# A change to a kernel

A Trainium2 kernel in raw Bass. Each change is traced through the code before it is run; then its result is given, and at the end why.

## The inputs

From the reference program:

~~~python
kernel_name = 'mk_gnn_resnorm_d1_gnn_r32_d9e19a'
~~~

The reference program's inputs, by name, type and shape:

~~~text
x: float32 [3125, 128]
src: int32 [50000]
dst: int32 [50000]
L0_gnn_q1_w: float32 [128, 256]
L0_gnn_q1_b: float32 [256]
L0_gnn_k1_w: float32 [128, 256]
L0_gnn_k1_b: float32 [256]
L0_gnn_v1_w: float32 [128, 256]
L0_gnn_v1_b: float32 [256]
L0_gnn_s1_w: float32 [128, 128]
L0_gnn_s1_b: float32 [128]
L0_gnn_q2_w: float32 [128, 256]
L0_gnn_q2_b: float32 [256]
L0_gnn_k2_w: float32 [128, 256]
L0_gnn_k2_b: float32 [256]
L0_gnn_v2_w: float32 [128, 256]
L0_gnn_v2_b: float32 [256]
L0_gnn_s2_w: float32 [128, 128]
L0_gnn_s2_b: float32 [128]
L0_gnn_lin1_w: float32 [128, 128]
L0_gnn_lin1_b: float32 [128]
L0_gnn_lin2_w: float32 [128, 128]
L0_gnn_lin2_b: float32 [128]
~~~

## The kernel

This version passes the check below. Parts that the changes do not touch are left out, as marked.

~~~python
import concourse.bass as bass
import numpy as np
from concourse import mybir
from concourse.alu_op_type import AluOpType as ALU
from contextlib import ExitStack
P = 128
NODES, EDGES, F, HEADS = 3125, 50000, 128, 2
CHUNKS = -(-EDGES // P)
BINS = -(-NODES // P)
SLOTS = BINS * P
PAD_NODE = SLOTS - 1
FULL = EDGES // P
TAIL = EDGES - FULL * P
CT = -(-CHUNKS // P)
SIZES = (26, 38) + 6 * (48,) + (40, 24)
STARTS = tuple(int(n) for n in np.cumsum((0,) + SIZES))
NBLK, BLK, STEPS = len(SIZES), max(SIZES), STARTS[-1]
RING = 98
UN = 4
BC = 8
GQ = 8
S_SLOTS = 9
DVE_EVERY = 8
TAIL_SLOTS = 24
NB = 3
G = 4
BR = G * HEADS + 2
ENDS = 65
MASK_TILE = 12
PE_AHEAD = 1
T_AHEAD = 2
LATE_ROWS, LATE_DST, LATE_MASKS = 1, 6, 7
NGR = -(-BINS // G)
C1 = F + 1
CW = HEADS * C1
ROW_SETS = -(-NBLK // G)
BIG = 1e30
EPS_LN = 1e-5
FAR = -1e4
BLOCK_OF = tuple(j for j in range(NBLK) for _ in range(SIZES[j]))
assert CHUNKS + BINS - 1 <= STEPS and STEPS % BC == 0
assert LATE_ROWS + 2 * (ROW_SETS - 1) < LATE_DST and LATE_MASKS + T_AHEAD + 2 <= MASK_TILE
assert LATE_MASKS + 1 + BINS <= SIZES[0] + S_SLOTS
def group(g):
    k = min(G, BINS - g * G)
    return g * G, k, k * P
def program(nc, A, out):
    f32, i32, bf16 = mybir.dt.float32, mybir.dt.int32, mybir.dt.bfloat16
    ACT = mybir.ActivationFunctionType
    AX = mybir.AxisListType.X
    x_d, src_d, dst_d = A["x"], A["src"], A["dst"]
    h_d = nc.dram_tensor("h_rows", (SLOTS, F), f32, kind="Internal").ap()
    dl_d = nc.dram_tensor("local_dst_rows", (STEPS, P), bf16, kind="Internal").ap()
    ctx = ExitStack()
    with ctx:
        def sb(name, shape, dt=f32):
            return ctx.enter_context(nc.sbuf_tensor(name, shape, dt))
        def sem(name):
            return ctx.enter_context(nc.semaphore(name))
        x_rows = sb("x_rows", [P, BINS, F])
        xT = sb("xT", [P, SLOTS])
        gathered = sb("gathered", [P, RING, C1])
        table = sb("table", [P, BINS, 3, CW], bf16)
        acc = sb("acc", [P, BINS, CW])
        def lender(whole):
            used = [0]
            def lend(shape, dt=f32):
                n = int(np.prod(shape))
                w = n // 2 if dt == bf16 else n
                v = whole[:, used[0]:used[0] + w]
                used[0] += w
                v = v if dt == f32 else v.bitcast(dt)
                if len(shape) == 2:
                    v = v.rearrange("p (a b) -> p a b", a=shape[0])
                if len(shape) == 3:
                    v = v.rearrange("p (a b c) -> p a b c", a=shape[0], b=shape[1])
                return v
            return lend
        tmp = lender(acc[:, :, :].rearrange("p t c -> p (t c)"))
        src_i = tmp([CT, P], i32)
        dst_i = tmp([CT, P], i32)
        src_f = tmp([CT, P])
        dst_f = tmp([CT, P])
        before = tmp([CT, STEPS])
# ... lines 85 to 107 left out
        tmp = lender(gathered[:, :, :].rearrange("p s c -> p (s c)"))
        u_n = [tmp([G * HEADS, C1]) for _ in range(2)]
        uT = [tmp([HEADS, G * P]) for _ in range(2)]
        den = tmp([NGR, G * HEADS])
# ... lines 112 to 121 left out
        chunk128 = sb("chunk128", [P, CT])
        key = sb("key", [P, CT])
        keyprev = sb("keyprev", [P, CT])
        part128 = sb("part128", [P, 1])
        src_e = sb("src_e", [P, STEPS], i32)
        ndl_e = sb("ndl_e", [P, STEPS])
        bin_i = sb("bin_i", [1, STEPS], i32)
        link = sb("link", [2, STEPS + 1])
        linkneg = sb("linkneg", [2, STEPS + 1])
        carry_f = sb("carry_f", [2, STEPS])
        carry_b = sb("carry_b", [2, STEPS])
        seg_f = sb("seg_f", [BLK, NBLK, P], bf16)
        seg_b = sb("seg_b", [BLK, NBLK, P], bf16)
        in_last = sb("in_last", [BLK, NBLK, P], bf16)
        in_first = sb("in_first", [BLK, NBLK, P], bf16)
        first_hot = sb("first_hot", [P, NBLK])
        ident = sb("ident", [P, P])
        ones = sb("ones", [2, P])
        col_f = sb("col_f", [P, P])
        col_b = sb("col_b", [P, P], bf16)
        ncol_b = sb("ncol_b", [P, P], bf16)
        part_f = sb("part_f", [P, 1])
        wv = sb("wv", [P, 2, HEADS * F])
        wskip = sb("wskip", [P, 2, F])
        bq = sb("bq", [P, 2, HEADS])
        bk = sb("bk", [P, 2, HEADS])
        bias_rows = sb("bias_rows", [BR, 2, G * F])
        ratio = sb("ratio", [BR, 2, P])
        qk = sb("qk", [P, 2, CW])
        bias3 = sb("bias3", [65, 2, CW], bf16)
        ones_b = sb("ones_b", [65, P], bf16)
        dl_bc = sb("dl_bc", [P, 2, BC * P], bf16)
        hot_t = sb("hot_t", [P, 2, UN, P], bf16)
        apart = sb("apart", [P, UN, P], bf16)
        whot = sb("whot", [P, UN, HEADS, P])
        junk = sb("junk", [P, UN, HEADS, C1])
        alpha = sb("alpha", [P, 2, HEADS, BLK])
        below = sb("below", [P, 2, HEADS, BLK])
        a_row = sb("a_row", [BLK, HEADS, P])
        a_end = sb("a_end", [BLK, 4, P])
        m_end = sb("m_end", [BLK, 4])
        run_f = sb("run_f", [2, BLK + 1])
        run_b = sb("run_b", [2, BLK + 1])
        link_m = sb("link_m", [2, 2, BLK])
        link_c = sb("link_c", [BLK, 4])
        max_f = sb("max_f", [BLK, HEADS, P])
        max_b = sb("max_b", [BLK, HEADS, P])
        max_s = sb("max_s", [BLK, HEADS, P])
        a_off = sb("a_off", [BLK, HEADS, P])
        drop = sb("drop", [2, 2])
        shrink = sb("shrink", [2, 1])
        shrink_d = sb("shrink_d", [2, 2])
        shrink_1 = sb("shrink_1", [P, 2])
        factor = sb("factor", [P, 2])
        left = sb("left", [P, 2, CW])
        ps = ctx.enter_context(nc.psum_tensor("ps", [P, 8, 512], f32))
        bank_t = [ps[:, i, :] for i in (0, 1, 2)]
        bank_u = [ps[:, i, :] for i in (3, 4, 5)]
        bank_s, bank_r = ps[:, 6, :], ps[:, 7, :]
# ... lines 181 to 185 left out
        SEMS = """pads_set consts_set edges_in x_in weights_in dve_step ident_ready sel_ready prep_mm
        prep_copied rb_ready first_mm masks_ready ones_set weights_tp weights_tp_copied wk_bias
        bq_ready qk_mm qk_ready bias_ready hot_t_ready t_ready alpha_ready apart_act apart_dve whot_ready
        u_ready u_added row_tp row_ready ends_ready m_end_ready m_end_tp link_m_ready link_tp drop_ready
        shrink_ready shrink_d_ready factor_mm off_ready off_tp below_ready scan_step acc_clear
        x_tp xT_ready un_ready node_step uT_tp uT_act uT_dve projected rows_read h_tp hT_ready
        t_mm part1 left_ready part2 part3 var_ready std_ready y_ready y_out""".split()
        S = {n: sem(n) for n in SEMS}
        got = [sem(f"got{k}") for k in range(GQ)]
        h_saved = [sem(f"h_saved{k}") for k in range(2)]
        rows_out = [sem(f"rows_out{k}") for k in range(ROW_SETS)]
        dl_in = [sem(f"dl_in{k}") for k in range(2)]
        banks = [bank_s, bank_r]
        block = ctx.enter_context(nc.Block())
        N_EDGE_DMA = 6 + CT
        N_WEIGHT_DMA = 2 * (5 + 2 + G + 2)
        PREP = 3 + ROW_SETS
        NAMES = [("q1", "q2"), ("k1", "k2"), ("v1", "v2"), ("s1", "s2"), ("lin1", "lin2")]
        AHEAD = {"ACT": 2, "DVE": 3}
        SCAN_LINKS = 9
        def chain(eng, s, base=0):
            n = [0]
            def link_(ins):
                n[0] += 1
                ins.then_inc(s, 1)
                eng.wait_ge(s, base + n[0])
            link_.n = n
            return link_
        def rev(t):
            return t[:, ::-1]
        def bins_of(etype, step):
            _, v = nc.values_load_multi_w_load_instructions(
                bin_i[0:1, step:step + UN], engines=[etype], min_val=0, max_val=BINS - 1,
                skip_runtime_bounds_check_because="a step's bin is step - chunk, within 0..24 by the staircase")
            return v
        def slots():
            t = c = 0
            while c < STEPS:
                j = next((j for j in range(NBLK) if 0 <= t - STARTS[j + 1] < S_SLOTS), None)
                k = max((j for j in range(NBLK) if STARTS[j + 1] + S_SLOTS <= t), default=None)
                n = 0
                if k is not None:
                    since, width = t - STARTS[k + 1] - S_SLOTS + 1, (SIZES + (TAIL_SLOTS,))[k + 1]
                    n = min(STARTS[k] + SIZES[k] * since // width, STARTS[k + 1]) - c
                yield (t if t < STEPS else None), ((j, t - STARTS[j + 1]) if j is not None else None), range(c, c + n)
                t, c = t + 1, c + n
        by_dve = [False] * STEPS
        for a, _, cs in slots():
            for c in cs:
                by_dve[c] = a is None or c % DVE_EVERY == 1
        def made(l, c, dve):
            return l * by_dve.count(dve) + by_dve[:c + 1].count(dve)
        @block.sync
        def _(sp):
            sp.wait_ge(S["pads_set"], 4)
            three = (CT - 1) * P
            for d, t in ((dst_d, dst_i), (src_d, src_i)):
                sp.dma_start(t[:, 0:CT - 1, :],
                             d[0:three * P].rearrange("(t p e) -> p t e", p=P, e=P)).then_inc(S["edges_in"], 16)
                sp.dma_start(t[0:FULL - three, CT - 1, :],
                             d[three * P:FULL * P].rearrange("(p e) -> p e", e=P)).then_inc(S["edges_in"], 16)
                sp.dma_start(t[FULL - three:FULL - three + 1, CT - 1, 0:TAIL],
                             d[FULL * P:EDGES].rearrange("(p e) -> p e", p=1)).then_inc(S["edges_in"], 16)
            with nc.allow_non_contiguous_dma(reason="one value of each chunk"):
                lastcol = dst_d[0:FULL * P].rearrange("(c e) -> c e", e=P)[:, P - 1:P]
                sp.dma_start(prev_i[1:P, 0:1], lastcol[0:P - 1, :]).then_inc(S["edges_in"], 16)
                for t in range(1, CT):
                    n = min(P, CHUNKS - t * P)
                    sp.dma_start(prev_i[0:n, t:t + 1],
                                 lastcol[t * P - 1:t * P - 1 + n, :]).then_inc(S["edges_in"], 16)
            sp.dma_start(x_rows[:, 0:BINS - 1, :],
                         x_d[0:(BINS - 1) * P, :].rearrange("(t p) f -> p t f", p=P)).then_inc(S["x_in"], 16)
            sp.dma_start(x_rows[0:NODES - (BINS - 1) * P, BINS - 1, :],
                         x_d[(BINS - 1) * P:NODES, :]).then_inc(S["x_in"], 16)
            def store_rows(w):
                sp.wait_ge(S["rb_ready"], w + 1)
                for j in range(G * w, min(G * (w + 1), NBLK)):
                    sp.dma_start(dl_d[STARTS[j]:STARTS[j + 1], :], dl_rb[0:SIZES[j], j, :]).then_inc(rows_out[w], 16)
            store_rows(0)
            dl_flat = dl_d.rearrange("(o s) e -> o (s e)", o=1)
            per_layer = STEPS // BC
            for l in range(2):
                for q in range(per_layer):
                    n = l * per_layer + q
                    if l == 0 and q == 2:
                        for w in range(1, ROW_SETS):
                            store_rows(w)
                    if n >= 2:
                        sp.wait_ge(S["hot_t_ready"], (n - 1) * (BC // UN))
                    w = BLOCK_OF[(q + 1) * BC - 1] // G
                    if l == 0 and (q == 0 or w != BLOCK_OF[q * BC - 1] // G):
                        sp.wait_ge(rows_out[w], 16 * len(range(G * w, min(G * (w + 1), NBLK))))
                    sp.dma_start(dl_bc[:, n % 2, :],
                                 dl_flat[:, q * BC * P:(q + 1) * BC * P].to_broadcast([P, BC * P])
                                 ).then_inc(dl_in[n % 2], 16)
                if l == 0:
                    for g in range(NGR):
                        t0, k, _ = group(g)
                        sp.wait_ge(S["rows_read"], g + 1)
                        sp.dma_start(h_d.rearrange("(t p) f -> p t f", p=P)[:, t0:t0 + k, :],
                                     h_out[g % 2][:, 0:k, :]).then_inc(h_saved[g % 2], 16)
            for g in range(NGR):
                t0, k, _ = group(g)
                sp.wait_ge(S["y_ready"], g + 1)
                if t0 + k < BINS:
                    sp.dma_start(out[t0 * P:(t0 + k) * P, :].rearrange("(t p) f -> p t f", p=P),
                                 x_rows[:, t0:t0 + k, :]).then_inc(S["y_out"], 16)
                else:
                    assert k == 1
                    sp.dma_start(out[t0 * P:NODES, :], x_rows[0:NODES - t0 * P, t0, :]).then_inc(S["y_out"], 16)
            sp.wait_ge(S["y_out"], 16 * NGR)
        @block.gpsimd
        def _(pool):
            nc.gpsimd.memset(dst_i[:, CT - 1, :], PAD_NODE).then_inc(S["pads_set"], 1)
            nc.gpsimd.memset(src_i[:, CT - 1, :], 0).then_inc(S["pads_set"], 1)
            nc.gpsimd.memset(prev_i[:, 0:1], 0)
            nc.gpsimd.memset(prev_i[:, 1:CT], PAD_NODE).then_inc(S["pads_set"], 1)
            nc.gpsimd.memset(x_rows[:, BINS - 1, :], 0.0).then_inc(S["pads_set"], 1)
            nc.gpsimd.memset(bias_rows[:, :, :], 0.0).then_inc(S["pads_set"], 1)
            nc.gpsimd.memset(ratio[:, :, :], 1.0)
            nc.gpsimd.memset(ends[:, :, :], 0.0)
            def iota(t, step, n, base_step):
                return nc.gpsimd.iota(t, [[step, n]], base=0, channel_multiplier=base_step,
                                      allow_small_or_imprecise_dtypes=True)
            iota(chunk_f[:, :], P, CT, 1)
            iota(chunk128[:, :], P * P, CT, P)
            iota(step_f, 1, STEPS, 0)
            iota(step128, P, STEPS, 0)
            iota(part128[:, :], 0, 1, P)
            iota(col_f[:, :], 1, P, 0)
            iota(part_f[:, :], 0, 1, 1).then_inc(S["consts_set"], 1)
            nc.gpsimd.memset(gathered[:, :, F:C1], 1.0).then_inc(S["ones_set"], 1)
            pool.wait_ge(S["prep_copied"], 1)
            for l, rows in enumerate((x_d, h_d)):
                if l == 1:
                    for k in range(2):
                        pool.wait_ge(h_saved[k], 16 * len(range(k, NGR, 2)))
                    nc.gpsimd.memset(gathered[:, :, F:C1], 1.0).then_inc(S["ones_set"], 1)
                for t in range(STEPS):
                    n = l * STEPS + t
                    if t >= RING:
                        pool.wait_ge(S["u_ready"], n - RING + 1)
                    if n >= GQ:
                        pool.wait_ge(got[n % GQ], 16 * (n // GQ))
                    nc.gpsimd.indirect_dma_start(
                        out=gathered[:, t % RING, 0:F], out_offset=None, in_=rows[:, :],
                        in_offset=bass.IndirectOffsetOnAxis(ap=src_e[:, t:t + 1], axis=0),
                    ).then_inc(got[n % GQ], 16)
        @block.scalar
        def _(act):
            for l in range(2):
                for n, t in enumerate((wq, wk, wv, wskip, wlin)):
                    act.dma_start(t[:, l, :], A[f"L0_gnn_{NAMES[n][l]}_w"][:, :]).then_inc(S["weights_in"], 16)
            act.wait_ge(S["pads_set"], 5)
            with nc.allow_non_contiguous_dma(reason="biases as columns"):
                for l in range(2):
                    def bias(n):
                        return A[f"L0_gnn_{NAMES[n][l]}_b"]
                    for n, t in enumerate((bq, bk)):
                        act.dma_start(t[:, l, :], bias(n).rearrange("(h k) -> k h", h=HEADS)).then_inc(S["weights_in"], 16)
                    for t in range(G):
                        act.dma_start(bias_rows[HEADS * t:HEADS * (t + 1), l, t * F:(t + 1) * F],
                                      bias(2).rearrange("(h k) -> h k", h=HEADS)).then_inc(S["weights_in"], 16)
                    for n in (3, 4):
                        act.dma_start(bias_rows[BR - 5 + n:BR - 4 + n, l, :].rearrange("o (t k) -> o t k", t=G),
                                      bias(n).rearrange("(o a k) -> o a k", o=1, a=1).to_broadcast([1, G, F])
                                      ).then_inc(S["weights_in"], 16)
            for m in range(4):
                act.wait_ge(S["weights_tp"], m + 1)
                nc.scalar.copy(wqT[:, m, :], bank_t[m % 2][:, 0:F])
                nc.scalar.copy(wkT[:, m, 0:F], bank_t[m % 2][:, F:2 * F]).then_inc(S["weights_tp_copied"], 1)
            def row_set(w):
                act.wait_ge(S["prep_copied"], w + 3)
                nc.scalar.copy(dl_rb[:, G * w:min(G * (w + 1), NBLK), :],
                               dl_r[:, G * w:min(G * (w + 1), NBLK), :]).then_inc(S["rb_ready"], 1)
            row_set(0)
            for m in range(4):
                l, h = divmod(m, 2)
                act.wait_ge(S["qk_mm"], m + 1)
                nc.scalar.mul(qk[:, l, h * C1:(h + 1) * C1], bank_u[m % 2][:, 0:C1], F ** -0.5)
                nc.scalar.mul(qk_bias[:, l, h * C1:(h + 1) * C1], bank_u[m % 2][:, 256:256 + C1],
                              F ** -0.5).then_inc(S["qk_ready"], 1)
            for g in range(NGR):
                t0, k, w = group(g)
                act.wait_ge(S["x_tp"], g + 1)
                nc.scalar.copy(xT[:, t0 * P:t0 * P + w], bank_x[g % 2][:, 0:w]).then_inc(S["xT_ready"], 1)
            def split(l, k):
                n = l * BINS + k
                if k < BINS:
                    if l == 0 and k == MASK_TILE:
                        act.wait_ge(S["masks_ready"], 1)
                        for w in range(ROW_SETS):
                            act.wait_ge(rows_out[w], 16 * len(range(G * w, min(G * (w + 1), NBLK))))
                    if l == 1 and k == MASK_TILE:
                        for i in range(2):
                            act.wait_ge(h_saved[i], 16 * len(range(i, NGR, 2)))
                    act.wait_ge(S["t_mm"], n + 1)
                    nc.scalar.copy(table[:, k, 0, :], bank_u[n % NB][:, 0:CW]).then_inc(S["part1"], 1)
                if k >= 1:
                    act.wait_ge(S["left_ready"], n)
                    nc.scalar.copy(table[:, k - 1, 1, :], left[:, (n - 1) % 2, :]).then_inc(S["part2"], 1)
            def scan(l, j, piece):
                s, r = l * NBLK + j, SIZES[j]
                if piece == 0:
                    act.wait_ge(S["row_tp"], s + 1)
                    nc.scalar.copy(a_row[0:r, :, :].rearrange("p h e -> p (h e)"),
                                   bank_s[0:r, 0:2 * P]).then_inc(S["row_ready"], 1)
                if piece == 4:
                    act.wait_ge(S["drop_ready"], s + 1)
                    nc.scalar.activation(shrink[:, :], drop[:, 1:2], ACT.Exp,
                                         scale=-1.0).then_inc(S["shrink_ready"], 1)
                if piece == 8:
                    act.wait_ge(S["off_tp"], s + 1)
                    nc.scalar.copy(below[:, j % 2, :, 0:r], bank_s[:, 256:256 + 2 * r].rearrange("p (h e) -> p h e", h=HEADS)
                                   ).then_inc(S["below_ready"], 1)
            def far_apart(l, c):
                if l * STEPS + c >= UN:
                    act.wait_ge(S["whot_ready"], l * STEPS + c - UN + 1)
                nc.scalar.activation(apart[:, c % UN, :], col_b[:, :], ACT.Square,
                                     bias=ndl_e[:, c:c + 1]).then_inc(S["apart_act"], 1)
            def weigh(l, c):
                n, j = l * STEPS + c, BLOCK_OF[c]
                if c == STARTS[j]:
                    act.wait_ge(S["below_ready"], l * NBLK + j + 1)
                if by_dve[c]:
                    act.wait_ge(S["apart_dve"], made(l, c, True))
                else:
                    act.wait_ge(S["apart_act"], made(l, c, False))
                if n >= UN:
                    act.wait_ge(S["u_ready"], n - UN + 1)
                for h in range(HEADS):
                    o = c - STARTS[j]
                    last = nc.scalar.activation(whot[:, c % UN, h, :], apart[:, c % UN, :], ACT.Exp, scale=FAR,
                                                bias=below[:, j % 2, h, o:o + 1])
                last.then_inc(S["whot_ready"], 1)
            for l in range(2):
                for k in range(T_AHEAD + 1):
                    split(l, k)
                for a, s, cs in slots():
                    if l == 0:
                        for w in range(1, ROW_SETS):
                            if a == LATE_ROWS + 2 * w - 1:
                                row_set(w)
                    if a is not None and a + T_AHEAD + 1 <= BINS:
                        split(l, a + T_AHEAD + 1)
                    if s is not None:
                        scan(l, *s)
                    for c in cs:
                        for k in range(c + AHEAD["ACT"] if c else 0, min(c + AHEAD["ACT"] + 1, STEPS)):
                            if not by_dve[k]:
                                far_apart(l, k)
                        weigh(l, c)
                for g in range(NGR + 3):
                    if g < NGR:
                        t0, k, w = group(g)
                        m = l * NGR + g
                        act.wait_ge(S["uT_tp"], m + 1)
                        if g >= 2:
                            act.wait_ge(S["projected"], m - 1)
                        nc.scalar.copy(ratio[0:k * HEADS, g % 2, :], bank_w[0:k * HEADS, g % 2 * P:(g % 2 + 1) * P])
                        nc.scalar.copy(uT[g % 2][:, 0, 0:w], bank_x[g % 2][:, 0:w]).then_inc(S["uT_act"], 1)
                    if l == 0 and 2 <= g < NGR + 2:
                        q = g - 2
                        t0, k, w = group(q)
                        act.wait_ge(S["h_tp"], q + 1)
                        nc.scalar.copy(xT[:, t0 * P:t0 * P + w], bank_b[:, 0:w]).then_inc(S["hT_ready"], 1)
                    if l == 1 and 2 <= g < NGR + 2:
                        t0, k, _ = group(g - 2)
                        act.wait_ge(S["var_ready"], g - 1)
                        nc.scalar.activation(std[:, t0:t0 + k], vare[:, t0:t0 + k], ACT.Sqrt).then_inc(S["std_ready"], 1)
        @block.tensor
        def _(pe):
            PE = mybir.EngineType.PE
            pe.wait_ge(S["sel_ready"], 1)
            def prepare(r):
# ... lines 461 to 463 left out
                if r in (0, 1, PREP - 1):
                    src = {0: src_f, 1: ends}.get(r, dst_f)
                    for t in range(CT):
                        last = nc.tensor.matmul(b[0:ENDS if r == 1 else P, 0:STEPS], src[:, t, :], sel[:, t, :],
                                                start=(t == 0), stop=(t == CT - 1))
                else:
                    for j in range(G * (r - 2), min(G * (r - 1), NBLK)):
                        for t in range(CT):
                            last = nc.tensor.matmul(b[0:SIZES[j], (j % G) * P:(j % G + 1) * P],
                                                    sel[:, t, STARTS[j]:STARTS[j + 1]], dst_f[:, t, :],
                                                    start=(t == 0), stop=(t == CT - 1))
                last.then_inc(S["prep_mm"], 1)
            def x_tiles(g):
                t0, k, w = group(g)
                if g >= 2:
                    pe.wait_ge(S["xT_ready"], g - 1)
                for t in range(k):
                    last = nc.tensor.transpose(bank_x[g % 2][:, t * P:(t + 1) * P], x_rows[:, t0 + t, :], ident[:, :])
                last.then_inc(S["x_tp"], 1)
# ... lines 483 to 495 left out
            for m in range(4):
                l, h = divmod(m, 2)
                pe.wait_ge(S["weights_tp_copied"], m + 1)
                if m >= 2:
                    pe.wait_ge(S["qk_ready"], m - 1)
                nc.tensor.matmul(bank_u[m % 2][:, 0:C1], wqT[:, m, :], wkT[:, m, :], start=True, stop=True)
                pe.wait_ge(S["bq_ready"], m + 1)
                nc.tensor.matmul(bank_u[m % 2][:, 256:256 + C1], bq_wide, wkT[:, m, :],
                                 start=True, stop=True).then_inc(S["qk_mm"], 1)
            pe.wait_ge(S["x_in"], 32)
            for g in range(NGR):
                x_tiles(g)
            def late_prepare(a):
                for w in range(1, ROW_SETS):
                    if a == LATE_ROWS + 2 * (w - 1):
                        prepare(2 + w)
                if a == LATE_DST - 1:
                    prepare(PREP - 1)
                if a == LATE_MASKS:
                    pe.wait_ge(S["prep_copied"], PREP)
                    nc.tensor.matmul(bank_r[:, 0:STEPS], ones[0:1, :], firsts[0:1], start=True, stop=True
                                     ).then_inc(S["first_mm"], 1)
            def make_t(l, k):
                n = l * BINS + k
                if l == 0 and k == 0:
                    pe.wait_ge(S["qk_ready"], 4)
                    pe.wait_ge(S["bias_ready"], 1)
                if k % G == 0:
                    pe.wait_ge(S[("xT_ready", "hT_ready")[l]], k // G + 1)
                if k == 0 and l == 1:
                    pe.wait_ge(S["rows_read"], NGR)
                    pe.wait_ge(S["hT_ready"], NGR)
                if n >= NB:
                    pe.wait_ge(S["left_ready"], n - NB + 1)
                nc.tensor.matmul(bank_u[n % NB][:, 0:CW], xT[:, k * P:(k + 1) * P], qk[:, l, :], start=True, stop=False)
                nc.tensor.matmul(bank_u[n % NB][:, 0:CW], ones_b[:, :], bias3[:, l, :],
                                 start=False, stop=True).then_inc(S["t_mm"], 1)
            def step_t(l, t, b):
                n = l * STEPS + t
                if t % UN == 0:
                    pe.wait_ge(S["hot_t_ready"], n // UN + 1)
                if n >= NB:
                    pe.wait_ge(S["alpha_ready"], n - NB + 1)
                for part in range(3):
                    last = nc.tensor.matmul(bank_t[n % NB][:, 0:CW], hot_t[:, n // UN % 2, t % UN, :],
                                            table[:, bass.ds(b, 1), part, :].rearrange("p o c -> p (o c)"),
                                            start=(part == 0), stop=(part == 2))
                last.then_inc(S["t_ready"], 1)
            def step_u(l, c):
                n = l * STEPS + c
                if n >= NB:
                    pe.wait_ge(S["u_added"], n - NB + 1)
                pe.wait_ge(S["whot_ready"], n + 1)
                for h in range(HEADS):
                    last = nc.tensor.matmul(bank_u[n % NB][:, h * C1:(h + 1) * C1], whot[:, c % UN, h, :],
                                            gathered[:, c % RING, :], start=True, stop=True)
                last.then_inc(S["u_ready"], 1)
            def scan(l, j, piece):
                s, r = l * NBLK + j, SIZES[j]
                if piece == 0:
                    pe.wait_ge(S["alpha_ready"], l * STEPS + STARTS[j + 1])
                    for h in range(HEADS):
                        last = nc.tensor.transpose(bank_s[0:r, h * P:(h + 1) * P], alpha[:, j % 2, h, 0:r], ident[:, :])
                    last.then_inc(S["row_tp"], 1)
                if piece == 2:
                    pe.wait_ge(S["m_end_ready"], s + 1)
                    for n in range(2):
                        last = nc.tensor.transpose(bank_r[0:2, n * 64:n * 64 + r], m_end[0:r, 2 * n:2 * n + 2],
                                                   ident[0:r, 0:r])
                    last.then_inc(S["m_end_tp"], 1)
                if piece == 4:
                    pe.wait_ge(S["link_m_ready"], s + 1)
                    for n in range(2):
                        last = nc.tensor.transpose(bank_r[0:r, 256 + 2 * n:258 + 2 * n], link_m[:, n, 0:r],
                                                   ident[0:2, 0:2])
                    last.then_inc(S["link_tp"], 1)
                if piece == 6:
                    pe.wait_ge(S["shrink_d_ready"], s + 1)
                    nc.tensor.matmul(bank_r[:, 300:302], ones[:, :], shrink_d[:, :],
                                     start=True, stop=True).then_inc(S["factor_mm"], 1)
                if piece == 7:
                    pe.wait_ge(S["off_ready"], s + 1)
                    for h in range(HEADS):
                        last = nc.tensor.transpose(bank_s[:, 256 + h * r:256 + (h + 1) * r], a_off[0:r, h, :],
                                                   ident[0:r, 0:r])
                    last.then_inc(S["off_tp"], 1)
# ... lines 582 to 644 left out
        def _(dve):
            DVE = mybir.EngineType.DVE
            V = nc.vector
# ... lines 648 to 651 left out
            for k in (0, 32, 64):
                V.memset(ones_b[k:k + 1, :], 1.0)
            V.tensor_scalar(ident[:, :], col_f[:, :], part_f[:, 0:1], None, ALU.is_equal).then_inc(S["ident_ready"], 1)
            dve.wait_ge(S["edges_in"], 16 * N_EDGE_DMA)
            V.tensor_scalar(lastbin_i[:, :], dst_i[:, :, P - 1], 7, None, ALU.arith_shift_right)
# ... lines 657 to 681 left out
            def copied(r, ins):
                ins.then_inc(S["prep_copied"], 1)
# ... lines 684 to 692 left out
            def row_set(w):
                dve.wait_ge(S["prep_mm"], w + 3)
                for j in range(G * w, min(G * (w + 1), NBLK)):
                    last = V.tensor_scalar(dl_r[0:SIZES[j], j, :],
                                           banks[w % 2][0:SIZES[j], (j % G) * P:(j % G + 1) * P],
                                           part128[0:SIZES[j], 0:1], float(STARTS[j] * P), ALU.subtract, ALU.subtract)
                copied(2 + w, last)
# ... lines 700 to 712 left out
            def split(l, k):
                n = l * BINS + k
                if k < BINS:
                    dve.wait_ge(S["part1"], n + 1)
                    if n >= 2:
                        dve.wait_ge(S["part3"], n - 1)
                    V.tensor_tensor(left[:, n % 2, :], bank_u[n % NB][:, 0:CW], table[:, k, 0, :],
                                    ALU.subtract).then_inc(S["left_ready"], 1)
                if k >= 1:
                    dve.wait_ge(S["part2"], n)
                    V.tensor_tensor(table[:, k - 1, 2, :], left[:, (n - 1) % 2, :], table[:, k - 1, 1, :],
                                    ALU.subtract).then_inc(S["part3"], 1)
            def penalty(o, i):
                return V.tensor_scalar(o, i, 1.0, BIG, ALU.subtract, ALU.mult)
            def masks():
                V.tensor_tensor(same[:, :, 0:P - 1], dl_r[:, :, 1:P], dl_r[:, :, 0:P - 1], ALU.is_equal)
                V.tensor_tensor(in_last[:, :, :], dl_r, dl_r[:, :, P - 1:P].to_broadcast([BLK, NBLK, P]), ALU.is_equal)
                V.tensor_tensor(in_first[:, :, :], dl_r, dl_r[:, :, 0:1].to_broadcast([BLK, NBLK, P]), ALU.is_equal)
                V.tensor_tensor(link[:, 1:STEPS], lasts[:, 0:STEPS - 1], firsts[:, 1:STEPS], ALU.is_equal)
                step(V.tensor_tensor(single, firsts, lasts, ALU.is_equal))
                penalty(seg_f[:, :, 1:P], same[:, :, 0:P - 1])
                penalty(seg_b[:, :, 1:P], same[:, :, P - 2::-1])
# ... lines 735 to 741 left out
            def first_hots():
                dve.wait_ge(S["first_mm"], 1)
                for j in range(NBLK):
                    last = V.tensor_scalar(first_hot[:, j:j + 1], bank_r[:, STARTS[j]:STARTS[j] + 1], part_f[:, 0:1], None,
                                           ALU.is_equal)
                last.then_inc(S["masks_ready"], 1)
            def late_prepare(a):
                for w in range(1, ROW_SETS):
                    if a == LATE_ROWS + 2 * w - 1:
                        row_set(w)
                if a == LATE_DST:
                    dve.wait_ge(S["prep_mm"], PREP)
                    copied(PREP - 1, V.tensor_tensor(ndl_e[:, :], step128, banks[(PREP - 1) % 2][:, 0:STEPS],
                                                     ALU.subtract))
                if a == LATE_MASKS:
                    dve.wait_ge(S["prep_copied"], PREP)
                    masks()
                if a == LATE_MASKS + 1:
                    first_hots()
            def one_hot_t(q):
                n = q // (BC // UN)
                part = q % (BC // UN)
                if part == 0:
                    dve.wait_ge(dl_in[n % 2], 16 * (n // 2 + 1))
                V.tensor_scalar(hot_t[:, q % 2, :, :].rearrange("p k e -> p (k e)"),
                                dl_bc[:, n % 2, part * UN * P:(part + 1) * UN * P], part_f[:, 0:1], None,
                                ALU.is_equal).then_inc(S["hot_t_ready"], 1)
            def step_alpha(l, t):
                n, j = l * STEPS + t, BLOCK_OF[t]
                if n >= UN:
                    dve.wait_ge(S["alpha_ready"], n - UN + 1)
                dve.wait_ge(got[n % GQ], 16 * (n // GQ + 1))
                dve.wait_ge(S["t_ready"], n + 1)
                for h in range(HEADS):
                    last = V.scalar_tensor_tensor(
                        out=junk[:, t % UN, h, :], in0=bank_t[n % NB][:, h * C1:(h + 1) * C1], scalar=1.0,
                        in1=gathered[:, t % RING, :], op0=ALU.mult, op1=ALU.mult,
                        accum_out=alpha[:, j % 2, h, t - STARTS[j]:t - STARTS[j] + 1])
                last.then_inc(S["alpha_ready"], 1)
            def far_apart(l, c):
                n = l * STEPS + c
                if n >= UN:
                    dve.wait_ge(S["whot_ready"], n - UN + 1)
                V.tensor_scalar(apart[:, c % UN, :], ncol_b[:, :], ndl_e[:, c:c + 1], None,
                                ALU.not_equal).then_inc(S["apart_dve"], 1)
            def step_add(l, c, b):
                n = l * STEPS + c
                if n >= 1:
                    dve.wait_ge(S["u_added"], n)
                dve.wait_ge(S["u_ready"], n + 1)
                bin_acc = acc[:, bass.ds(b, 1), :].rearrange("p o c -> p (o c)")
                V.tensor_tensor(bin_acc, bank_u[n % NB][:, 0:CW], bin_acc, ALU.add).then_inc(S["u_added"], 1)
            def scan(l, j, piece):
                s = l * NBLK + j
                ln = chain(dve, S["scan_step"], s * SCAN_LINKS + {1: 0, 3: 1, 5: 4, 6: 6, 7: 7}.get(piece, 0))
                p0, r = STARTS[j], SIZES[j]
                if piece == 1:
                    dve.wait_ge(S["row_ready"], s + 1)
                    for n, mask in enumerate((in_last, in_first)):
                        last = V.tensor_tensor(a_end[0:r, 2 * n:2 * n + 2, :], a_row[0:r, :, :],
                                               mask[0:r, j:j + 1, :].to_broadcast([r, HEADS, P]), ALU.add)
                    ln(last)
                    V.tensor_reduce(m_end[0:r, :], a_end[0:r, :, :], AX, ALU.max).then_inc(S["m_end_ready"], 1)
                if piece == 3:
                    dve.wait_ge(S["m_end_tp"], s + 1)
                    V.tensor_tensor_scan(run_f[:, 1:r + 1], carry_f[:, p0:p0 + r], bank_r[0:2, 0:r],
                                         run_f[:, 0:1], ALU.add, ALU.max)
                    ln(V.tensor_tensor_scan(rev(run_b[:, BLK - r:BLK]), carry_b[:, STEPS - p0 - r:STEPS - p0],
                                            rev(bank_r[0:2, 64:64 + r]),
                                            -BIG, ALU.add, ALU.max))
                    V.tensor_tensor(link_m[:, 0, 0:r], run_f[:, 0:r], linkneg[:, p0:p0 + r], ALU.add)
                    V.tensor_tensor(link_m[:, 1, 0:r], run_b[:, BLK - r + 1:BLK + 1], linkneg[:, p0 + 1:p0 + r + 1],
                                    ALU.add).then_inc(S["link_m_ready"], 1)
                    ln(V.scalar_tensor_tensor(out=drop[:, 0:1], in0=run_b[:, BLK - r:BLK - r + 1], scalar=run_f[:, 0:1],
                                              in1=run_f[:, 0:1], op0=ALU.max, op1=ALU.subtract))
                    V.tensor_tensor(drop[:, 1:2], drop[:, 0:1], link[:, p0:p0 + 1], ALU.mult).then_inc(S["drop_ready"], 1)
                    ln(V.tensor_copy(run_f[:, 0:1], run_f[:, r:r + 1]))
                if piece == 5:
                    dve.wait_ge(S["link_tp"], s + 1)
                    ln(V.tensor_copy(link_c[0:r, :], bank_r[0:r, 256:260]))
                    dve.wait_ge(S["shrink_ready"], s + 1)
                    V.tensor_scalar(shrink_d[:, :], ident[0:2, 0:2], shrink[:, 0:1], None,
                                    ALU.mult).then_inc(S["shrink_d_ready"], 1)
                    for h in range(HEADS):
                        V.tensor_tensor_scan(max_f[0:r, h, :], seg_f[0:r, j, :], a_row[0:r, h, :],
                                             link_c[0:r, h:h + 1], ALU.add, ALU.max)
                        last = V.tensor_tensor_scan(rev(max_b[0:r, h, :]), seg_b[0:r, j, :], rev(a_row[0:r, h, :]),
                                                    link_c[0:r, 2 + h:3 + h], ALU.add, ALU.max)
                    last.then_inc(S["scan_step"], 1)
                if piece == 6:
                    dve.wait_ge(S["scan_step"], s * SCAN_LINKS + 6)
                    ln(V.tensor_tensor(max_s[0:r, :, :], max_f[0:r, :, :], max_b[0:r, :, :], ALU.max))
                    V.tensor_tensor(a_off[0:r, :, :], a_row[0:r, :, :], max_s[0:r, :, :], ALU.subtract
                                    ).then_inc(S["off_ready"], 1)
                if piece == 7:
                    dve.wait_ge(S["factor_mm"], s + 1)
                    ln(V.tensor_scalar(shrink_1[:, :], bank_r[:, 300:302], 1.0, None, ALU.subtract))
                    V.tensor_scalar(factor[:, :], shrink_1[:, :], first_hot[:, j:j + 1], 1.0,
                                    ALU.mult, ALU.add).then_inc(S["scan_step"], 1)
            def rescale(l, j, b):
                s = l * NBLK + j
                dve.wait_ge(S["scan_step"], (s + 1) * SCAN_LINKS)
                if s > 0:
                    dve.wait_ge(S["u_added"], l * STEPS + STARTS[j])
                for h in range(HEADS):
                    o = acc[:, bass.ds(b, 1), h * C1:(h + 1) * C1].rearrange("p o c -> p (o c)")
                    last = V.tensor_scalar(o, o, factor[:, h:h + 1], None, ALU.mult)
                last.then_inc(S["ends_ready"], 1)
                dve.wait_ge(S["ends_ready"], s + 1)
            step(V.memset(run_f[:, 0:1], -BIG))
            for l in range(2):
                if l == 1:
                    step(V.memset(run_f[:, 0:1], -BIG))
                for k in range(T_AHEAD + 1):
                    split(l, k)
                dve.wait_ge(S["ones_set"], l + 1)
                q0 = l * (STEPS // UN)
                one_hot_t(q0)
                for a, s, cs in slots():
                    if l == 0:
                        late_prepare(a)
                    if a is not None:
                        if a + T_AHEAD + 1 <= BINS:
                            split(l, a + T_AHEAD + 1)
                        if 0 <= a - LATE_MASKS - 1 < BINS:
                            V.memset(acc[:, a - LATE_MASKS - 1, :], 0.0).then_inc(S["acc_clear"], 1)
                        if a % UN == 1 and a // UN + 1 < STEPS // UN:
                            one_hot_t(q0 + a // UN + 1)
                        step_alpha(l, a)
                    if s is not None:
                        scan(l, *s)
                    for c in cs:
                        if c == 0:
                            dve.wait_ge(S["acc_clear"], (l + 1) * BINS)
                        else:
                            step_add(l, c - 1, b[(c - 1) % UN])
                        for k in range(c + AHEAD["DVE"] if c else 0, min(c + AHEAD["DVE"] + 1, STEPS)):
                            if by_dve[k]:
                                far_apart(l, k)
                        if c % UN == 0:
                            b = bins_of(DVE, c)
                        if c in STARTS:
                            rescale(l, BLOCK_OF[c], b[c % UN])
                step_add(l, STEPS - 1, b[UN - 1])
                dve.wait_ge(S["u_added"], (l + 1) * STEPS)
                def normalise(g):
                    t0, k, _ = group(g)
                    m = l * NGR + g
                    sums = acc[:, t0:t0 + k, :].rearrange("p t (h c) -> p (t h) c", h=HEADS)
                    d, r = den[:, g, 0:2 * k], rden[:, g, 0:2 * k]
                    if g >= 2:
# ... lines 893 to 896 left out
                    V.tensor_tensor(u_n[g % 2][:, 0:2 * k, :], sums,
                                    r.rearrange("p (t o) -> p t o", o=1).to_broadcast([P, 2 * k, C1]),
                                    ALU.mult).then_inc(S["un_ready"], 1)
                normalise(0)
# ... lines 901 to 940 left out
_INS = ["x", "src", "dst"] + [f"L0_gnn_{n}_{k}" for n in ("q1", "k1", "v1", "s1", "q2", "k2", "v2", "s2", "lin1", "lin2")
                              for k in ("w", "b")]
def kernel(**inputs):
# ... lines 944 to 949 left out
    for name in _INS:
        a = _np.ascontiguousarray(inputs[name])
        arrays[f"in_{name}"] = a
        args[name] = nc.dram_tensor(f"in_{name}", a.shape, _mybir.dt.from_np(a.dtype), kind="ExternalInput").ap()
    out = nc.dram_tensor("out", (NODES, F), _mybir.dt.float32, kind="ExternalOutput").ap()
# ... lines 955 to 958 left out
~~~

## The check

Each version is built for the chip and then run in the instruction-level simulator with its race detector on. The run must end, and the outputs must be finite and agree with the reference within bounds. A version can fail by a data race, a semaphore race, a deadlock, NaN or inf, wrong values, a read of memory that it has not written, or a refusal by the build. The simulator fills memory that was never written with NaN and refuses most reads of bytes that still belong to an earlier tile.

## Change 1, to the kernel above

~~~diff
--- before.py
+++ after.py
@@ -19,7 +19,7 @@
 UN = 4
 BC = 8
 GQ = 8
-S_SLOTS = 9
+S_SLOTS = 8
 DVE_EVERY = 8
 TAIL_SLOTS = 24
 NB = 3
~~~

### Trace

1. The single hunk changes `S_SLOTS` from 9 to 8. It touches two asserts' inputs and the generator `slots()`. Through that generator it touches the scan schedule on ACT, DVE and PE, the edge schedule `cs`, and `by_dve`. No buffer shape, PSUM bank or semaphore is altered directly.

2. Does an assert stop the build? BINS = ceil(3125/128) = 25, CHUNKS = ceil(50000/128) = 391, and STEPS = 26+38+288+40+24 = 416. The only assert that names the constant is `LATE_MASKS + 1 + BINS <= SIZES[0] + S_SLOTS`: 7+1+25 = 33 against 26+8 = 34. It holds, with one to spare. None of the other asserts reads `S_SLOTS`.

3. Run `slots()` by hand. The scan part is `0 <= t - STARTS[j + 1] < S_SLOTS`, yielding `(j, t - STARTS[j + 1])`. For block 0, STARTS[1] = 26, so t = 26 to 33 yield pieces 0 to 7. At t = 34 the difference is 8, which is not below 8, so `s` is None. For a middle block, j = 4, STARTS[5] = 26+38+144 = 208, and t = 208 to 215 again yield 0 to 7. For the last, STARTS[10] = 416, and t = 416 to 423 yield 0 to 7. Piece number 8 is yielded for no block.

4. The edge part begins when `STARTS[j + 1] + S_SLOTS <= t`. At t = 34, since = 34-26-8+1 = 1, width = 38 and 26*1//38 = 0, so `cs` is empty. At t = 35, 26*2//38 = 1 and c = 0 is scheduled. For the last block, 24 tail slots from t = 424 bring c to 416, so the generator terminates during the build.

5. Which pieces do the engines need? The printed DVE bodies use 1, 3, 5, 6, 7, and PE uses 0, 2, 4, 6, 7. ACT uses 0, 4 and `if piece == 8:`. That last body waits `S["off_tp"]`, copies `bank_s[:, 256:256 + 2 * r]` into `below[:, j % 2, :, 0:r]` and does `.then_inc(S["below_ready"], 1)`. ACT reaches it only through `scan(l, *s)`, and `s` never carries 8. Therefore the copy and the increment are never emitted.

6. Does something else raise `below_ready`? In the printed code the name appears in SEMS, in that increment and in one wait: `if c == STARTS[j]: act.wait_ge(S["below_ready"], l * NBLK + j + 1)` in `weigh`. At l = 0, c = 0, j = 0 the wait is for 1, while the semaphore stays at 0. The parts left out lie in other engines' sections and setup; by their places none is ACT's scan, and they cannot be read here.

7. Could ACT read the unwritten `below` instead of stopping? In `weigh` the wait precedes the Exp activations whose `bias=below[...]`, and ACT runs its stream in order. The NaN-filled bytes are therefore never reached; ACT is parked at its first `weigh`, in slot 35.

8. Follow the others. PE's `step_u(0, 0)` waits `S["whot_ready"]` for 1, which only `weigh` increments, so PE stops there. DVE passes `acc_clear` 25: the memset for bin 24 comes at a = 32, before c = 0. Its `rescale` for block 0 waits `scan_step` for 9; the chain gives 1+3+2+1+2 = 9 (pieces 1, 3, 5, 6, 7), which is met because piece 7 is still emitted. DVE then stops in `step_add(0, 0)` on `u_ready` 1. Pool stops at t = 98 on `u_ready` 1, and SP stalls on `hot_t_ready`. No engine can release ACT.

9. Does a race appear sooner? Up to slot 33 the slot sequence is the same as with 9. Piece 7 on PE writes bank_s columns 256 onward after `off_ready`, which DVE raises only after work depending on `row_ready`, so ACT's earlier read of bank_s is finished. Nobody reads those columns now. Block 1's piece 0 at t = 64 would write bank_s again, but the engines are stopped well before that slot. `by_dve` is recomputed alike for `far_apart` and `made`, so those counts agree.

10. Weighing: the asserts hold, no earlier conflict is visible, and the missing piece 8 leaves a wait for `below_ready` >= 1 with no increment on every schedule. Unread bytes and wrong values are never reached. The forecast is a deadlock, with ACT at its first `weigh` as the root.

Verdict before the run: it deadlocks (chance of passing: 2 in 100).

### Result

The version deadlocked.

~~~text
DeadlockException: Deadlock detected!
simulate(): machine quiescent with 15 timeline(s) still parked — deadlock:
  Core 0: ACT is stuck at I-4478 (EventSemaphore, just before kernel.py:418): below_ready (Sem142) is 0 and must be >= 1. Nothing found on this core adds to it.
  Core 0: PL is stuck at I-720 (EventSemaphore, just before kernel.py:330): u_ready (Sem127) is 0 and must be >= 1. PE I-10550 (Matmult, kernel.py:550) would add 1, but comes 1 instruction after I-10549, where PE is stuck; 831 more instructions would add to it.
  Core 0: SP is stuck at I-92 (DMACopy, kernel.py:278): hot_t_ready (Sem121) is 10 and must be >= 12. DVE I-34632 (TensorScalarPtr, kernel.py:766) would add 1, but comes 1 instruction after I-34630, where DVE is stuck; 197 more instructions would add to it.
  Core 0: PE is stuck at I-10549 (Matmult, kernel.py:550): whot_ready (Sem126) is 0 and must be >= 1. ACT I-4480 (Activation, kernel.py:418) would add 1, but comes 2 instructions after I-4478, where ACT is stuck; 831 more instructions would add to it.
  Core 0: DVE is stuck at I-34630 (TensorTensor, kernel.py:793): u_ready (Sem127) is 0 and must be >= 1. PE I-10550 (Matmult, kernel.py:550) would add 1, but co
~~~

## Trying a fix

Step 5 found this fault. ACT I-4478 needs `below_ready` at least 1 and sees 0, with nothing adding to it: `slots()` never yields piece 8. Within eight slots, piece 7 can carry ACT's copy and increment, because its `off_tp` wait already supplies the order.

~~~diff
--- before.py
+++ after.py
@@ -395,5 +395,5 @@
                     nc.scalar.activation(shrink[:, :], drop[:, 1:2], ACT.Exp,
                                          scale=-1.0).then_inc(S["shrink_ready"], 1)
-                if piece == 8:
+                if piece == 7:
                     act.wait_ge(S["off_tp"], s + 1)
                     nc.scalar.copy(below[:, j % 2, :, 0:r], bank_s[:, 256:256 + 2 * r].rearrange("p (h e) -> p h e", h=HEADS)
~~~

The copy and increment now come in the last yielded slot, before the block's first `weigh`. The new risk is a cycle: ACT waits for PE's piece 7 in the same slot, and PE's loop is left out. ACT already waits for PE's piece 0 that way, with edge steps in the slot, so PE likely scans before `step_u`. PE's own wait, `off_ready`, comes from DVE's earlier slot. The counts and the reuse order of `below` stay unchanged. Chance of passing: 91 in 100.

The patched version passed the check.

The run confirms that the copy and its increment fit in piece 7 within eight slots, with no cycle; the patched version was not run on a chip. The patch cures the fault. It gives up the slot between PE's transposes and ACT's copy. `weigh`, before its wait at `c == STARTS[j]`, is another place for that copy, which was not tried. The forecast guessed at PE's left-out loop. Its "The counts" stay "unchanged" is false for `below_ready`: from no increments to 20.

## Why change 1 failed

The deciding rule comes from the code: a wait needs an emitted increment, and a branch on a piece number that the generator never yields emits nothing. Before the change, `S_SLOTS = 9` protected these lines: it yielded pieces 0 to 8, the highest that any printed `scan` tests.

A chip running this program would hang as well; the Trainium skill's page on debugging hangs names unsatisfiable semaphore waits as a cause of kernel hangs. That was not run.

The trace in hindsight. The forecast of a deadlock was right. Step 5 decided it. Steps 7 and 8 place the stops where the message has them for ACT, PE, DVE and Pool, and SP is on the semaphore that step 8 names.

Step 1 is false in "It touches two asserts' inputs": one assert names `S_SLOTS`, as step 2 then says.

Step 6 left a doubt over unprinted lines; the message closes it, since nothing on the core adds to the semaphore. PE's main loop is left out, so its stop in step 8 rested on unseen order; the message confirms the stop. No second fault was named, and the patched version passed with eight slots kept.

To carry over. When a constant bounds how many numbered pieces a schedule yields, list every `piece ==` branch on every engine and check that the highest one is still yielded, above all if it holds the only increment of a waited semaphore. An assert on the same constant may guard something else, as this one did.
